# A change to a kernel

A Trainium2 kernel in Tile for eight cores. Each change is traced through the code before it is run; then its result is given, and at the end why.

## The inputs

From the reference program:

~~~python
kernel_name = 'mk_xattn_ffn_d1_seqx_r8_7f13d6'
~~~

The reference program's inputs, by name, type and shape, before any split over the cores:

~~~text
x: bfloat16 [8, 256, 256]
ctx_512: bfloat16 [8, 1601, 64]
L0_xattn_Wq: bfloat16 [2048, 256]
L0_xattn_w_kc_q: bfloat16 [16, 128, 192]
L0_xattn_w_kc_kv: bfloat16 [16, 128, 64]
L0_xattn_W_qr: bfloat16 [16, 192, 64]
L0_xattn_W_kr: bfloat16 [16, 64, 64]
L0_xattn_Wo: bfloat16 [256, 2048]
L0_ffn_in_gamma: bfloat16 [256]
L0_ffn_in_beta: bfloat16 [256]
L0_ffn_agg_w: bfloat16 [256, 256]
L0_ffn_agg_b: bfloat16 [256]
L0_ffn_pn_gamma: bfloat16 [256]
L0_ffn_pn_beta: bfloat16 [256]
L0_ffn_d1_w: bfloat16 [256, 1024]
L0_ffn_d1_b: bfloat16 [1024]
L0_ffn_d2_w: bfloat16 [1024, 256]
L0_ffn_d2_b: bfloat16 [256]
L0_ffn_bc_w: bfloat16 [256, 256]
L0_ffn_bc_b: bfloat16 [256]
L0_ffn_gate_w: bfloat16 [256, 256]
L0_ffn_gate_b: bfloat16 [256]
L0_ffn_out_gamma: bfloat16 [256]
L0_ffn_out_beta: bfloat16 [256]
~~~

## The kernel

This version passes the check below.

~~~python
import contextlib
import numpy as np
import ml_dtypes
from concourse import mybir, bass
F32 = mybir.dt.float32
BF = mybir.dt.bfloat16
I32 = mybir.dt.int32
AF = mybir.ActivationFunctionType
ALU = mybir.AluOpType
AX = mybir.AxisListType
W8 = ("core_a", "core_b", "hbm")
NCH = 13
SUM_LO, SUM_HI = 1e-30, 1e30
ERF_A = [0.00022905065861350646, 0.0034082910107109506, 0.050955695062380861, 0.18520832239976145, 1.128379143519084]
ERF_B = [-1.1791602954361697e-7, 2.3547966471313185e-5, 0.0010179625278914885, 0.014070470171167667, 0.11098505178285362, 0.49746925110067538, 1.0]
def input_shard_spec():
    return {
        "x": (W8, None, None),
        "ctx_512": (W8, None, None),
        "L0_xattn_Wq": (W8, None),
        "L0_xattn_w_kc_q": (W8, None, None),
        "L0_xattn_w_kc_kv": (W8, None, None),
        "L0_xattn_W_qr": (W8, None, None),
        "L0_xattn_W_kr": (W8, None, None),
        "L0_xattn_Wo": (None, W8),
    }
def _tables():
    inv = 1.0 / 10000.0 ** (np.arange(0, 64, 2, dtype=np.float32) / np.float32(64))
    t = np.arange(1601, dtype=np.float32)
    fr = t[:, None] * inv[None, :]
    sin = np.repeat(np.sin(fr), 2, axis=-1)
    cos = np.repeat(np.cos(fr), 2, axis=-1)
    sgn = np.concatenate([-np.ones(32), np.ones(32)]).astype(np.float32)
    sin = sin * sgn[None]
    ct = np.zeros((128, NCH, 64), np.float32)
    st = np.zeros((128, NCH, 64), np.float32)
    mk = np.zeros((128, NCH), np.float32)
    for p in range(123):
        ct[p] = cos[p * 13:(p + 1) * 13]
        st[p] = sin[p * 13:(p + 1) * 13]
        mk[p] = 1
    ct[123, 11:13] = cos[1599:1601]
    st[123, 11:13] = sin[1599:1601]
    mk[123, 11:13] = 1
    a = np.concatenate([ct[:, :4].reshape(128, -1), st[:, :4].reshape(128, -1), mk], axis=1)
    b = np.concatenate([ct[:, 4:].reshape(128, -1), st[:, 4:].reshape(128, -1)], axis=1)
    return a.astype(ml_dtypes.bfloat16), b.astype(ml_dtypes.bfloat16)
def _pad_mask():
    m = np.zeros((1, NCH, 128), np.float32)
    m[0, :, 123:] = -1e30
    m[0, 11:13, 123] = 0
    o = np.zeros((128, 7, 128), np.float32)
    o[0] = m[0, 0::2]
    o[64, :6] = m[0, 1::2]
    return o.reshape(128, 896).astype(ml_dtypes.bfloat16)
def kernel(tc, ins, outs):
    nc = tc.nc
    V, A, T, G, S = nc.vector, nc.scalar, nc.tensor, nc.gpsimd, nc.sync
    g = lambda n: ins["L0_xattn_" + n]
    f = lambda n: ins["L0_ffn_" + n]
    x, ctx, out = ins["x"], ins["ctx_512"], outs[0]
    ta, tb_ = _tables()
    tabA_d = nc.inline_tensor(ta, name="ropeA")
    tabB_d = nc.inline_tensor(tb_, name="ropeB")
    idn = np.zeros((128, 130), np.float32)
    idn[:, :128] = np.eye(128)
    idn[127, 128] = 1
    neg_d = nc.inline_tensor(_pad_mask(), name="padmask")
    id_d = nc.inline_tensor(idn.astype(ml_dtypes.bfloat16), name="ident")
    ET = mybir.EngineType
    RG = [list(range(8))]
    with contextlib.ExitStack() as es:
        cst = es.enter_context(tc.sbuf_pool(name="cst", bufs=1))
        wk = es.enter_context(tc.sbuf_pool(name="wk", bufs=2))
        pp = es.enter_context(tc.sbuf_pool(name="pp", bufs=3))
        psS = es.enter_context(tc.psum_pool(name="psS", bufs=2))
        psA = es.enter_context(tc.psum_pool(name="psA", bufs=1))
        psM = es.enter_context(tc.psum_pool(name="psM", bufs=1))
        psZ = es.enter_context(tc.psum_pool(name="psZ", bufs=1))
        es.enter_context(tc.manual_schedule(engines={ET.PE, ET.DVE, ET.Activation, ET.Pool, ET.SP}))
        def c(name, shape, dt=BF):
            return cst.tile(shape, dt, name=name, tag=name)
        def w(name, shape, dt=F32):
            return wk.tile(shape, dt, name=name, tag=name)
        def pm(name, shape, dt=F32):
            return psM.tile(shape, dt, name=name, tag="m")
        def pz(name, shape, dt=F32):
            return psZ.tile(shape, dt, name=name, tag="z")
        def pS(name, shape, dt=F32):
            return psS.tile(shape, dt, name=name, tag="S")
        aall = c("aall", [128, 8, 256])
        nall = c("nall", [128, 8, 256])
        gall = c("gall", [128, 8, 256])
        evs = [c("every%d" % st, [128, 8, 258 - 2 * st]) for st in range(2)]
        evf = c("everyf", [128, 8, 512])
        cc = es.enter_context(tc.collective(replica_groups=RG, shared_outs=[aall[:], nall[:], gall[:], evs[0][:], evs[1][:], evf[:]], sems=6))
        s0, s1, s2 = cc.sems[0], cc.sems[1], cc.sems[4]
        ident = c("ident_sb", [128, 130])
        wq = c("wq", [128, 2, 256])
        wkq = c("wkq", [128, 2, 192])
        wqr = c("wqr", [96, 2, 2, 64])
        wkr = c("wkr", [64, 2, 64])
        wkv = c("wkv", [128, 2, 64])
        wo = c("wo", [128, 2, 256])
        xs = c("xs", [128, 2, 256])
        kv = c("kv", [128, NCH, 64])
        tabA = c("tabA", [128, 512 + NCH])
        tabB = c("tabB", [128, 9 * 128])
        warm = c("warm", [128, 512])
        nhalf = c("nhalf", [128, 1], F32)
        onesc = c("onesc", [128, 1])
        V.memset(warm[:], 0.0)
        V.memset(kv[96:128], 0.0)
        V.memset(nhalf[:], -0.5)
        G.memset(onesc[:], 1.0)
        S.dma_start(out=xs[:], in_=x[0, :, :].rearrange("(t p) d -> p t d", p=128))
        S.dma_start(out=wq[:], in_=g("Wq")[:, :].rearrange("(h k) d -> k h d", h=2))
        S.dma_start(out=wkq[:], in_=g("w_kc_q")[:, :, :].rearrange("h k q -> k h q"))
        S.dma_start(out=ident[:], in_=id_d[:, :])
        for a in range(2):
            S.dma_start(out=wqr[:, a], in_=g("W_qr")[:, 96 * a:96 * a + 96, :].rearrange("h q r -> q h r"))
        S.dma_start(out=wkr[:], in_=g("W_kr")[:, :, :].rearrange("h d r -> d h r"))
        ctxv = ctx[0, 0:1599, :].rearrange("(p c) d -> p c d", c=NCH)
        S.dma_start(out=kv[0:123, 0:4], in_=ctxv[:, 0:4, :])
        S.dma_start(out=tabA[:], in_=tabA_d[:, :])
        S.dma_start(out=kv[0:123, 4:13], in_=ctxv[:, 4:13, :])
        S.dma_start(out=kv[123:124, 11:13, :], in_=ctx[0:1, 1599:1601, :])
        S.dma_start(out=tabB[:], in_=tabB_d[:, :])
        S.dma_start(out=wkv[:], in_=g("w_kc_kv")[:, :, :].rearrange("h k d -> k h d"))
        S.dma_start(out=wo[:], in_=g("Wo")[:, :].rearrange("(t p) k -> p t k", p=128))
        gw = c("gw", [128, 2, 256])
        S.dma_start(out=gw[:], in_=f("gate_w")[:, :].rearrange("(c p) n -> p c n", p=128))
        prm = c("prm", [20, 128])
        r0 = 0
        for nm, n in (("in_gamma", 2), ("in_beta", 2), ("agg_b", 2), ("pn_gamma", 2), ("pn_beta", 2), ("d2_b", 2), ("d1_b", 8)):
            S.dma_start(out=prm[r0:r0 + n, :], in_=f(nm)[:].rearrange("(c p) -> c p", p=128))
            r0 += n
        prmT = c("prmT", [128, 20], F32)
        ing, inb, aggb, png, pnb, d2b = [prmT[:, 2 * i:2 * i + 2] for i in range(6)]
        d1b = prmT[:, 12:20]
        def ldb(name):
            t = c("b_" + name, [128, 256])
            S.dma_start(out=t[:], in_=f(name)[:].partition_broadcast(128))
            return t
        aggw = c("aggw", [128, 2, 256])
        S.dma_start(out=aggw[:], in_=f("agg_w")[:, :].rearrange("(c p) n -> p c n", p=128))
        d1w = c("d1w", [128, 2, 1024])
        S.dma_start(out=d1w[:], in_=f("d1_w")[:, :].rearrange("(c p) n -> p c n", p=128))
        d2w = c("d2w", [128, 8, 256])
        S.dma_start(out=d2w[:], in_=f("d2_w")[:, :].rearrange("(j p) n -> p j n", p=128))
        bcw = c("bcw", [128, 2, 256])
        S.dma_start(out=bcw[:], in_=f("bc_w")[:, :].rearrange("(c p) n -> p c n", p=128))
        bcb, gb, og, ob = [ldb(n) for n in ("bc_b", "gate_b", "out_gamma", "out_beta")]
        idf = ident[:, 0:128]
        accs = [psA.tile([128, 512], F32, name="acc%d" % i, tag="acc%d" % i) for i in range(2)]
        def fill(n):
            for _ in range(n):
                T.matmul(accs[0][:], lhsT=warm[:, 0:128], rhs=warm[:], start=True, stop=True)
        fill(6)
        xn = c("xn", [128, 2, 256])
        mvx = c("mvx", [128, 2, 2], F32)
        stx = c("stx", [128, 2, 6], F32)
        rsx = c("rsx", [128, 2], F32)
        eps5 = c("eps5", [128, 1], F32)
        for t in range(2):
            V.bn_stats(stx[:, t, :], xs[:, t, :])
        for t in range(2):
            V.bn_aggr(mvx[:, t, :], stx[:, t, :])
        V.tensor_scalar(rsx[:], mvx[:, :, 1], 1e-5, None, ALU.add)
        G.tensor_tensor(rsx[:], rsx[:], nhalf[:].to_broadcast([128, 2]), ALU.pow)
        kvr = c("kvr", [128, NCH, 66])
        kvp = c("kvp", [128, 14, 64])
        tmp = c("tmp", [128, NCH, 64])
        tmp2 = c("tmp2", [128, NCH, 64])
        kvT = c("kvT", [128, 7, 128])
        q = c("q", [128, 8, 512])
        def rope(c0, c1, tab, base, n_):
            off = (c0 - base) * 64
            m_ = (c1 - c0) * 64
            cos = tab[:, off:off + m_].rearrange("p (c d) -> p c d", d=64)
            sin = tab[:, n_ * 64 + off:n_ * 64 + off + m_].rearrange("p (c d) -> p c d", d=64)
            V.tensor_tensor(tmp[:, c0:c1, 0:32], kv[:, c0:c1, 32:64], sin[:, :, 0:32], ALU.mult)
            V.tensor_tensor(tmp[:, c0:c1, 32:64], kv[:, c0:c1, 0:32], sin[:, :, 32:64], ALU.mult)
            V.tensor_tensor(tmp2[:, c0:c1, :], kv[:, c0:c1, :], cos, ALU.mult)
            V.tensor_tensor(kvp[:, c0:c1, :], tmp[:, c0:c1, :], tmp2[:, c0:c1, :], ALU.add)
        def kvtrans(k0, k1, pool):
            pk = pool("pkv", [128, k1 - k0, 128], BF)
            for k in range(k0, k1):
                T.transpose(pk[:, k - k0, :], kvp[:, 2 * k:2 * k + 2, :].rearrange("p c d -> p (c d)"), idf)
            V.tensor_copy(kvT[:, k0:k1, :], pk[:])
        pt1 = pz("pt1", [96, 2, 256])
        pt2 = pm("pt2", [96, 2, 256])
        for a, pt in ((0, pt1), (1, pt2)):
            for h in range(2):
                T.matmul(pt[:, h, :], lhsT=wkq[:, h, 96 * a:96 * a + 96], rhs=wq[:, h, :], start=(h == 0), stop=True, skip_group_check=True)
        tt_ = c("tt_", [96, 2, 2, 256])
        A.copy(tt_[:, 0], pt1[:])
        for t in range(2):
            V.tensor_scalar(xn[:, t, :], xs[:, t, :], mvx[:, t, 0:1], rsx[:, t:t + 1], ALU.subtract, ALU.mult)
        pw = pS("pw", [128, 256], BF)
        for a in range(2):
            T.transpose(pw[:, 96 * a:96 * a + 96], wqr[:, a].rearrange("q h r -> q (h r)"), ident[0:96, 0:96])
        T.transpose(pw[:, 192:256], wkr[:].rearrange("d h r -> d (h r)"), ident[0:64, 0:64])
        wT = c("wT", [128, 256])
        V.tensor_copy(wT[:], pw[:])
        A.copy(tt_[:, 1, 0], pt2[:, 0])
        V.tensor_copy(tt_[:, 1, 1], pt2[:, 1])
        px = pS("px", [128, 2, 256], BF)
        for t in range(2):
            for dc in range(2):
                T.transpose(px[:, dc, t * 128:(t + 1) * 128], xn[:, t, dc * 128:(dc + 1) * 128], idf)
        pb0, pb1 = pz("pb0", [96, 2, 64]), pm("pb1", [96, 2, 64])
        pbs = [pb0, pb1]
        bT = c("bT", [96, 2, 2, 64])
        for a in range(2):
            for h in range(2):
                T.matmul(pbs[h][:, a, :], lhsT=wT[64 * h:64 * h + 64, 96 * a:96 * a + 96], rhs=wT[64 * h:64 * h + 64, 192:256],
                         start=(a == 0), stop=True, skip_group_check=True)
        A.copy(bT[:, 0], pb0[:])
        V.tensor_copy(bT[:, 1], pb1[:])
        fill(1)
        xnT = c("xnT", [128, 2, 256])
        A.copy(xnT[:, 0], px[:, 0])
        V.tensor_copy(xnT[:, 1], px[:, 1])
        pa = pz("pa", [128, 2, 2, 64])
        n = 0
        for h in range(2):
            for dc in range(2):
                for a in range(2):
                    T.matmul(pa[:, dc, h, :], lhsT=tt_[:, a, h, dc * 128:(dc + 1) * 128], rhs=bT[:, h, a, :],
                             start=(n == 0), stop=(a == 1), skip_group_check=True)
                    n += 1
        amine = c("amine", [128, 2, 2, 64])
        A.copy(amine[:], pa[:])
        rope(0, 4, tabA, 0, 4)
        fill(1)
        kvtrans(0, 2, pm)
        pq = pz("pq0", [128, 2, 256])
        n = 0
        for h in range(2):
            for dc in range(2):
                for du in range(2):
                    T.matmul(pq[64 * du:64 * du + 64, h ^ du, :], lhsT=amine[:, dc, h, :], rhs=xnT[:, dc, :],
                             start=(n == 0), stop=(dc == 1), skip_group_check=True)
                n += 1
        fill(1)
        qv = q[:, 0, :].rearrange("p (t h s) -> p t h s", t=2, h=2)
        pqv = pq[:].rearrange("p h (t s) -> p t h s", t=2)
        A.copy(qv[:, 0], pqv[:, 0])
        V.tensor_copy(qv[:, 1], pqv[:, 1])
        nmine = c("nmine", [128, 256])
        gmine = c("gmine", [128, 256])
        aprm = c("aprm", [128, 8, 2, 2, 64])
        nn = c("nn", [128, 8, 512])
        items = []
        for gi in range(8):
            order = list(range(13)) if gi % 2 == 0 else [13] + list(range(12))
            for n, ch in enumerate(order):
                items.append((gi, ch, n == 0, n == 12))
        steps = [items[i:i + 2] for i in range(0, len(items), 2)]
        def scores(k):
            sp = pS("sp", [128, 2, 512])
            for hf, (gi, ch, _, _) in enumerate(steps[k]):
                T.matmul(sp[:, hf, :], lhsT=kvT[64 * hf:64 * hf + 64, ch // 2, :], rhs=q[64 * hf:64 * hf + 64, gi, :], start=True, stop=True)
            return sp
        sps = {0: scores(0), 1: scores(1)}
        rope(4, 8, tabB, 4, 9)
        rope(8, 13, tabB, 4, 9)
        V.tensor_copy(kvp[:, 13, :], kvp[:, 12, :])
        fill(1)
        kvtrans(2, 4, pm)
        fill(1)
        i0 = cc.remote_dma_broadcast_einops(aall[:], amine[:].rearrange("p a h d -> p (a h d)"), remote_sem=s0, repeat="R p f -> S p R f")
        G.tensor_copy(kvr[:, 0:4, 0:64], kvp[:, 0:4, :])
        G.tensor_copy(kvr[:, 0:NCH, 64:65], tabA[:, 512:512 + NCH].unsqueeze(2))
        pid = G.partition_id()
        slots = [None] + [((pid + j) & 7) for j in range(1, 8)]
        ctxT = c("ctxT", [128, 8, 256])
        ctxl = c("ctxl", [128, 8])
        ql = c("ql", [128, 8, 2])
        xT = c("xT", [128, 2, 256])
        gwc = c("gwc", [128, 2, 256])
        hbc = c("hbc", [128, 256], F32)
        hbcb = c("hbcb", [128, 256])
        onesb = c("onesb", [128, 128])
        ones = c("ones", [128, 128], F32)
        s6s = [c("s6_%d" % i, [128, 9], F32) for i in range(2)]
        woT = c("woT", [128, 2, 256])
        def g_setup():
            cc.wait_inc(s0, i0, acquire=[aall[:]])
            for j in range(1, 8):
                G.tensor_copy(aprm[:, j], aall[:, bass.ds(slots[j], 1), :].rearrange("p o (a h d) -> p (o a) h d", a=2, h=2))
            kvtrans(4, 7, pm)
            yield
            pw_ = pz("pwo", [128, 2, 256], BF)
            for h in range(2):
                for t in range(2):
                    T.transpose(pw_[:, h, t * 128:(t + 1) * 128], wo[:, t, h * 128:(h + 1) * 128], idf)
            V.tensor_copy(woT[:], pw_[:])
            yield
            pn = pz("pn", [128, 256])
            for h in range(2):
                T.matmul(pn[h * 64:(h + 1) * 64, :], lhsT=wkv[:, h, :], rhs=woT[:, h, :], start=True, stop=True, skip_group_check=True)
            V.tensor_copy(nmine[:], pn[:])
            i1 = cc.remote_dma_broadcast_einops(nall[:], nmine[:], remote_sem=s1, repeat="R p f -> S p R f")
            G.tensor_copy(nn[:, 0, 0:256], nmine[:])
            cc.wait_inc(s1, i1, acquire=[nall[:]])
            for j in range(1, 8):
                G.tensor_copy(nn[:, j, 0:256], nall[:, bass.ds(slots[j], 1), :].rearrange("p o n -> p (o n)"))
            yield
            pp_ = pz("pprm", [128, 20], BF)
            T.transpose(pp_[:], prm[:], ident[0:20, 0:20])
            V.tensor_copy(prmT[:], pp_[:])
            V.memset(ones[:], 1.0 / 256.0)
            for s6 in s6s:
                V.memset(s6[:], 0.0)
            V.memset(s6s[1][:, 5:6], 2e-6)
            gb2 = c("gb2", [128, 2, 2])
            V.tensor_copy(gb2[:, :, 0], png)
            V.tensor_copy(gb2[:, :, 1], pnb)
            yield
            pcb = pz("pcb", [128, 8, 2])
            n = 0
            for j in range(8):
                for ci in range(2):
                    T.matmul(pcb[:, j, :], lhsT=d1w[:, ci, j * 128:(j + 1) * 128], rhs=gb2[:, ci, :],
                             start=(n == 0), stop=(ci == 1), skip_group_check=True)
                    n += 1
            V.tensor_copy(csn[:], pcb[:, :, 0])
            V.tensor_tensor(bbn[:], pcb[:, :, 1], d1b, ALU.add)
            yield
        csn = c("csn", [128, 8], F32)
        bbn = c("bbn", [128, 8], F32)
        tg = c("tg", [128, 2])
        rsum = c("rsum", [128, 8, 4], F32)
        oks = c("oks", [128, 2, 32], F32)
        okb = c("okb", [128, 1])
        flag = c("flag", [1, 1], I32)
        def g_setup2():
            V.memset(onesb[:], 1.0 / 256.0)
            pnt = pz("pnt", [128, 2, 2, 64])
            for dc in range(2):
                for h in range(2):
                    T.matmul(pnt[:, dc, h, :], lhsT=woT[:, h, dc * 128:(dc + 1) * 128], rhs=wkv[:, h, :], start=(dc + h == 0), stop=True, skip_group_check=True)
            nT = c("nT", [128, 2, 128])
            V.tensor_copy(nT[:], pnt[:].rearrange("p a h d -> p a (h d)"))
            yield
            pcm = pz("pcm", [128, 256])
            for dc in range(2):
                T.matmul(pcm[:], lhsT=onesb[:], rhs=gw[:, dc, :], start=(dc == 0), stop=(dc == 1))
            for dc in range(2):
                V.tensor_tensor(gwc[:, dc, :], gw[:, dc, :], pcm[:], ALU.subtract)
            yield
            pxr = pz("pxr", [128, 2, 256], BF)
            for t in range(2):
                for dc in range(2):
                    T.transpose(pxr[:, dc, t * 128:(t + 1) * 128], xs[:, t, dc * 128:(dc + 1) * 128], idf)
            V.tensor_copy(xT[:], pxr[:])
            yield
            png_ = pz("png_", [128, 256])
            for dc in range(2):
                T.matmul(png_[:], lhsT=nT[:, dc, :], rhs=gwc[:, dc, :], start=(dc == 0), stop=(dc == 1))
            V.tensor_copy(gmine[:], png_[:])
            i2 = cc.remote_dma_broadcast_einops(gall[:], gmine[:], remote_sem=s2, repeat="R p f -> S p R f")
            G.tensor_copy(nn[:, 0, 256:512], gmine[:])
            yield
            cc.wait_inc(s2, i2, acquire=[gall[:]])
            for j in range(1, 8):
                G.tensor_copy(nn[:, j, 256:512], gall[:, bass.ds(slots[j], 1), :].rearrange("p o n -> p (o n)"))
            yield
        def g_q():
            for j in range(1, 8):
                if j == 1:
                    pq = pz("pq", [128, 2, 256])
                    n = 0
                    for h in range(2):
                        for dc in range(2):
                            for du in range(2):
                                T.matmul(pq[64 * du:64 * du + 64, h ^ du, :], lhsT=aprm[:, j, dc, h, :], rhs=xnT[:, dc, :],
                                         start=(n == 0), stop=(dc == 1), skip_group_check=True)
                            n += 1
                    V.tensor_copy(q[:, j, :].rearrange("p (t h s) -> p h t s", t=2, h=2), pq[:].rearrange("p h (t s) -> p h t s", t=2))
                    yield
                    continue
                pq = pz("pq", [128, 256])
                for dc in range(2):
                    T.matmul(pq[:], lhsT=aprm[:, j, dc].rearrange("p h d -> p (h d)"), rhs=xnT[:, dc, :], start=(dc == 0), stop=(dc == 1))
                if j < 4:
                    qd = q[:, j, :].rearrange("p (t h s) -> p t h s", t=2, h=2)
                    V.tensor_copy(qd[:, :, 0], pq[:].rearrange("p (t s) -> p t s", t=2))
                else:
                    g0, sl = 4 + (j - 4) // 2, j % 2
                    qd = q[:, g0:g0 + 3:2, sl * 256:(sl + 1) * 256].rearrange("p t (h s) -> p t h s", h=2)
                    for st in range(2):
                        V.tensor_copy(qd[:, 1 - st, 0], pq[:, st * 128:(st + 1) * 128])
                S.dma_start(out=qd[64:128, :, 1], in_=qd[0:64, :, 0])
                S.dma_start(out=qd[0:64, :, 1], in_=qd[64:128, :, 0])
                yield
        def g_chain():
            plq = pm("plq", [128, 8])
            n = 0
            for j in range(8):
                for dc in range(2):
                    src = amine[:, dc] if j == 0 else aprm[:, j, dc]
                    T.matmul(plq[:, j:j + 1], lhsT=src.rearrange("p h d -> p (h d)"), rhs=xnT[:, dc, 255:256],
                             start=(n == 0), stop=(dc == 1), skip_group_check=True)
                    n += 1
            for h in range(2):
                V.tensor_copy(ql[64 * h:64 * h + 64, :, h], plq[64 * h:64 * h + 64, :])
            S.dma_start(out=ql[64:128, :, 0], in_=ql[0:64, :, 0])
            S.dma_start(out=ql[0:64, :, 1], in_=ql[64:128, :, 1])
            yield
            pls = [pm("pl0", [128, 7, 16]), pz("pl1", [128, 7, 16])]
            for k in range(13):
                hf = k % 2
                T.matmul(pls[hf][:, k // 2, :], lhsT=kvT[64 * hf:64 * hf + 64, k // 2, :], rhs=ql[64 * hf:64 * hf + 64].rearrange("p j h -> p (j h)"),
                         start=(k < 2), stop=True, skip_group_check=True)
            yield
            pl = [c("pl_0", [128, 7, 16]), c("pl_1", [128, 6, 16])]
            A.activation(pl[0][:], pls[0][:], AF.Exp)
            A.activation(pl[1][:], pls[1][:, 0:6, :], AF.Exp)
            pol = pm("pol", [16, 65])
            for k in range(NCH):
                T.matmul(pol[:], lhsT=pl[k % 2][:, k // 2, :], rhs=kvr[:, k, 0:65], start=(k == 0), stop=(k == NCH - 1))
            rl = c("rl", [16, 1], F32)
            V.reciprocal(rl[:], pol[:, 64:65])
            cl = c("cl", [16, 2, 64])
            for du in range(2):
                V.tensor_scalar(cl[:, du, :], pol[:, 0:64], rl[:], None, ALU.mult)
            yield
            pcl = pm("pcl", [128, 16], BF)
            T.transpose(pcl[:], cl[:].rearrange("p a d -> p (a d)"), ident[0:16, 0:16])
            pclv = pcl[:].rearrange("p (g h) -> p g h", h=2)
            V.tensor_copy(ctxl[0:64, :], pclv[0:64, :, 0])
            V.tensor_copy(ctxl[64:128, :], pclv[64:128, :, 1])
            yield
            yield from g_thought(lambda r: ctxl[:, r:r + 1])
        def g_step(th, upd):
            ps = pm("pst", [128, 24])
            T.matmul(ps[:, 0:9], lhsT=ones[:], rhs=s6s[1][:], start=True, stop=True, skip_group_check=True)
            for j in range(8):
                for ci in range(2):
                    T.matmul(ps[:, 16 + j:17 + j], lhsT=d1w[:, ci, j * 128:(j + 1) * 128], rhs=tg[:, ci:ci + 1],
                             start=False, stop=(ci == 1), skip_group_check=True)
            mm = w("mm", [128, 3])
            V.tensor_reduce(mm[:], ps[:, 0:9].rearrange("p (a b) -> p a b", b=3), AX.X, ALU.add)
            thb = w("thb", [128, 2])
            V.tensor_tensor(thb[:], th, d2b, ALU.add)
            nv = w("nv", [128, 1])
            V.scalar_tensor_tensor(nv[:], mm[:, 0:1], mm[:, 2:3], mm[:, 1:2], ALU.mult, ALU.add)
            rs = w("rsn", [128, 1])
            G.tensor_tensor(rs[:], nv[:], nhalf[:], ALU.pow)
            hm = w("hm", [128, 8])
            V.scalar_tensor_tensor(hm[:], csn[:], mm[:, 2:3], ps[:, 16:24], ALU.mult, ALU.add)
            yield
            B = lambda nm: w(nm, [128, 8])
            hh, e, u = B("hh"), B("e"), B("u")
            V.scalar_tensor_tensor(hh[:], hm[:], rs[:], bbn[:], ALU.mult, ALU.add)
            V.tensor_scalar(e[:], hh[:], 0.7071067811865476, 3.7439211627767994, ALU.mult, ALU.min)
            V.tensor_scalar(e[:], e[:], -3.7439211627767994, None, ALU.max)
            V.tensor_tensor(u[:], e[:], e[:], ALU.mult)
            yield
            u2, u4 = B("u2"), B("u4")
            qa, qb, qc, pA, pB = B("qa"), B("qb"), B("qc"), B("pA"), B("pB")
            b0, b1, b2, b3, b4, b5, b6 = ERF_B[::-1]
            a0, a1, a2, a3, a4 = ERF_A[::-1]
            TS = lambda o, i_, m_, a_: V.tensor_scalar(o[:], i_[:], m_, a_, ALU.mult, ALU.add)
            V.tensor_tensor(u2[:], u[:], u[:], ALU.mult)
            TS(qb, u, b3, b2)
            TS(qc, u, b5, b4)
            TS(pB, u, a3, a2)
            V.tensor_tensor(u4[:], u2[:], u2[:], ALU.mult)
            V.tensor_tensor(qb[:], qb[:], u2[:], ALU.mult)
            V.scalar_tensor_tensor(qc[:], u2[:], b6, qc[:], ALU.mult, ALU.add)
            V.scalar_tensor_tensor(pB[:], u2[:], a4, pB[:], ALU.mult, ALU.add)
            TS(qa, u, b1, b0)
            TS(pA, u, a1, a0)
            yield
            V.tensor_tensor(qc[:], qc[:], u4[:], ALU.mult)
            V.tensor_tensor(pB[:], pB[:], u2[:], ALU.mult)
            V.tensor_tensor(qa[:], qa[:], qb[:], ALU.add)
            V.tensor_tensor(pA[:], pA[:], pB[:], ALU.add)
            V.tensor_tensor(qa[:], qa[:], qc[:], ALU.add)
            V.tensor_tensor(pA[:], pA[:], e[:], ALU.mult)
            V.reciprocal(qa[:], qa[:])
            hx = B("hx")
            V.tensor_scalar(hx[:], hh[:], 0.5, None, ALU.mult)
            V.tensor_tensor(pA[:], pA[:], qa[:], ALU.mult)
            hb_ = w("hb_", [128, 8], BF)
            V.scalar_tensor_tensor(hb_[:], pA[:], 1.0, hx[:], ALU.add, ALU.mult)
            yield
            pd = pm("pd", [128, 2])
            n = 0
            for co in range(2):
                for j in range(8):
                    T.matmul(pd[:, co:co + 1], lhsT=d2w[:, j, co * 128:(co + 1) * 128], rhs=hb_[:, j:j + 1],
                             start=(n == 0), stop=(j == 7), skip_group_check=True)
                    n += 1
            V.tensor_tensor(th, pd[:], thb[:], ALU.add)
            upd()
        def g_thought(col, slow=False):
            pxl = pm("pxl", [128, 2])
            for co in range(2):
                T.matmul(pxl[:, co:co + 1], lhsT=xs[:, 1, co * 128:(co + 1) * 128], rhs=ident[:, 128:129],
                         start=(co == 0), stop=False, skip_group_check=True)
            if slow:
                with tc.For_i(0, 8, 1) as r:
                    for co in range(2):
                        T.matmul(pxl[:, co:co + 1], lhsT=nn[:, bass.ds(r, 1), co * 128:(co + 1) * 128].rearrange("p o n -> p (o n)"), rhs=col(r),
                                 start=False, stop=False, skip_group_check=True)
            else:
                for co in range(2):
                    for r in range(8):
                        T.matmul(pxl[:, co:co + 1], lhsT=nn[:, r, co * 128:(co + 1) * 128], rhs=col(r),
                                 start=False, stop=(r == 7), skip_group_check=True)
            xl = s6s[0][:, 0:2]
            V.tensor_copy(xl, pxl[:])
            V.tensor_tensor(s6s[0][:, 3:5], xl, xl, ALU.mult)
            V.tensor_scalar(s6s[0][:, 6:8], xl, -1.0, None, ALU.mult)
            yield
            ps = pm("pst", [128, 9])
            T.matmul(ps[:], lhsT=ones[:], rhs=s6s[0][:], start=True, stop=True)
            mm = w("mm", [128, 3])
            V.tensor_reduce(mm[:], ps[:].rearrange("p (a b) -> p a b", b=3), AX.X, ALU.add)
            nv = w("nv", [128, 1])
            V.scalar_tensor_tensor(nv[:], mm[:, 0:1], mm[:, 2:3], mm[:, 1:2], ALU.mult, ALU.add)
            yl = c("yl", [128, 2], F32)
            V.tensor_scalar(yl[:], xl, mm[:, 0:1], None, ALU.subtract)
            V.tensor_scalar(nv[:], nv[:], 1.0 + 1e-6, 1e-11, ALU.mult, ALU.add)
            rs = w("rsn", [128, 1])
            G.tensor_tensor(rs[:], nv[:], nhalf[:], ALU.pow)
            V.tensor_tensor(yl[:], yl[:], ing, ALU.mult)
            zb = c("zb", [128, 2])
            yield
            V.scalar_tensor_tensor(zb[:], yl[:], rs[:], inb, ALU.mult, ALU.add)
            yield
            pth = pm("pth", [128, 2])
            for co in range(2):
                for ci in range(2):
                    T.matmul(pth[:, co:co + 1], lhsT=aggw[:, ci, co * 128:(co + 1) * 128], rhs=zb[:, ci:ci + 1],
                             start=(co + ci == 0), stop=(ci == 1), skip_group_check=True)
            th = s6s[1][:, 0:2]
            def upd():
                V.tensor_tensor(tg[:], th, png, ALU.mult)
                V.tensor_tensor(s6s[1][:, 3:5], th, th, ALU.mult)
                V.tensor_scalar(s6s[1][:, 6:8], th, -1.0, None, ALU.mult)
            V.tensor_tensor(th, pth[:], aggb, ALU.add)
            upd()
            if slow:
                with tc.For_i(0, 4, 1):
                    for _ in g_step(th, upd):
                        pass
            else:
                for step in range(4):
                    yield
                    yield from g_step(th, upd if step < 3 else lambda: None)
            thx = c("thx", [128, 2, 128])
            V.tensor_copy(thx[:], th.unsqueeze(2).to_broadcast([128, 2, 128]))
            yield
            pb = pm("pb", [128, 256])
            for ci in range(2):
                T.matmul(pb[:], lhsT=thx[:, ci, :], rhs=bcw[:, ci, :], start=(ci == 0), stop=(ci == 1))
            V.tensor_tensor(hbc[:], pb[:], bcb[:], ALU.add)
            V.tensor_scalar(hbc[:], hbc[:], 0.5, None, ALU.mult)
            V.tensor_copy(hbcb[:], hbc[:])
            yield
        def finish_group(gi):
            av = accs[gi % 2][:, 0:260].rearrange("p (b d) -> p b d", d=65)
            V.reciprocal(rsum[:, gi], av[:, :, 64])
            cn = w("cn", [128, 4, 64], BF)
            V.tensor_tensor(cn[:], av[:, :, 0:64], rsum[:, gi].unsqueeze(2).to_broadcast([128, 4, 64]), ALU.mult)
            return cn
        def do_finish(gi, cn):
            pt = (pz if gi < 3 else pm)("pt", [128, 2, 128], BF)
            for k in range(2):
                T.transpose(pt[:, k, :], cn[:, 2 * k:2 * k + 2, :].rearrange("p a d -> p (a d)"), idf)
            if gi < 4:
                V.tensor_copy(ctxT[:, gi, :].rearrange("p (a d) -> p a d", a=2), pt[:])
            else:
                st = 1 if gi < 6 else 0
                sl = 4 + 2 * (gi % 2)
                V.tensor_copy(ctxT[:, sl:sl + 2, st * 128:(st + 1) * 128], pt[:])
        pzt = {}
        def zslots(st, lo, hi):
            if st not in pzt:
                pzt[st] = pz("pzt", [128, 512])
                z = pzt[st]
                T.matmul(z[:, 0:256], lhsT=idf, rhs=xs[:, st, :], start=True, stop=False, skip_group_check=True)
                for dc in range(2):
                    T.matmul(z[:, 256:512], lhsT=xT[:, dc, st * 128:(st + 1) * 128], rhs=gwc[:, dc, :], start=False, stop=False, skip_group_check=True)
            z = pzt[st]
            for r in range(lo, hi):
                T.matmul(z[:], lhsT=ctxT[:, r, st * 128:(st + 1) * 128], rhs=nn[:, r, :], start=False, stop=(r == 7), skip_group_check=True)
        def g_tail(st, slow=None):
            z = pzt[st]
            mv = w("mv", [128, 2])
            s_ = w("st_", [128, 6])
            V.bn_stats(s_[:], z[:, 0:256])
            V.bn_aggr(mv[:], s_[:])
            rs = w("rs", [128, 1])
            V.tensor_scalar(rs[:], mv[:, 1:2], 1e-5, None, ALU.add)
            G.tensor_tensor(rs[:], rs[:], nhalf[:], ALU.pow)
            if st == 0 and slow is None:
                sv = rsum[:].rearrange("p g b -> p (g b)")
                V.tensor_scalar(oks[:, 0], sv, SUM_HI, None, ALU.is_le)
                V.scalar_tensor_tensor(oks[:, 1], sv, SUM_LO, oks[:, 0], ALU.is_ge, ALU.mult)
                V.tensor_reduce(okb[:], oks[:, 1], AX.X, ALU.min)
            yield
            xc = w("xc", [128, 256])
            V.tensor_scalar(xc[:], z[:, 0:256], mv[:, 0:1], None, ALU.subtract)
            zz = w("zz", [128, 256])
            V.scalar_tensor_tensor(zz[:], z[:, 256:512], rs[:], gb[:], ALU.mult, ALU.add)
            yield
            xb = w("xb", [128, 256])
            V.tensor_tensor(xb[:], z[:, 0:256], ob[:], ALU.add)
            yb = w("yb", [128, 256])
            V.scalar_tensor_tensor(yb[:], xc[:], rs[:], hbc[:], ALU.mult, ALU.add)
            yield
            tz = w("tz", [128, 256], BF)
            A.activation(tz[:], zz[:], AF.Tanh, scale=0.5)
            o = w("o", [128, 256])
            ot = w("ot", [128, 256], BF)
            V.tensor_tensor(ot[:], tz[:], hbcb[:], ALU.mult)
            V.tensor_tensor(o[:], ot[:], yb[:], ALU.add)
            yield
            s2 = w("st_", [128, 6])
            V.bn_stats(s2[:], o[:])
            m2 = w("mv", [128, 2])
            V.bn_aggr(m2[:], s2[:])
            r2 = w("rs", [128, 1])
            V.tensor_scalar(r2[:], m2[:, 1:2], 1e-6, None, ALU.add)
            G.tensor_tensor(r2[:], r2[:], nhalf[:], ALU.pow)
            yield
            wv = w("wv", [128, 256])
            V.scalar_tensor_tensor(wv[:], o[:], m2[:, 0:1], og[:], ALU.subtract, ALU.mult)
            fin = w("fin%d" % st, [128, 258 - 2 * st], BF) if slow is None else slow[:, st]
            if st == 0 and slow is None:
                V.tensor_copy(fin[:, 256:258], okb[:].to_broadcast([128, 2]))
            V.scalar_tensor_tensor(fin[:, 0:256], wv[:], r2[:], xb[:], ALU.mult, ALU.add)
            if slow is not None:
                yield
                return
            sm = cc.sems[2 + st]
            inc = cc.remote_dma_broadcast_einops(evs[st][:], fin[:], remote_sem=sm, repeat="R p f -> S p R f")
            cc.wait_inc(sm, inc, acquire=[evs[st][:]])
            S.dma_start(out=out[:, st * 128:(st + 1) * 128, :].rearrange("r p f -> p r f"), in_=evs[st][:, :, 0:256])
            yield
        def g_z(st, lst):
            for lo, hi in lst:
                zslots(st, lo, hi)
                yield
        cns = {}
        G.tensor_copy(kvr[:, 4:8, 0:64], kvp[:, 4:8, :])
        G.tensor_copy(kvr[:, 8:13, 0:64], kvp[:, 8:13, :])
        gens = {"S": g_setup(), "U": g_setup2(), "q": g_q(), "c": g_chain(),
                "z": g_z(1, [(0, 0), (0, 2), (2, 4), (4, 6), (6, 8)]), "t": g_tail(1),
                "y": g_z(0, [(0, 0), (0, 2), (2, 4), (4, 6)])}
        table = {
            0: "S", 1: "S", 2: "q", 3: "S", 4: "c", 5: "q", 6: "S", 7: "q", 8: "c", 9: "c", 10: "cT0", 11: "cq", 12: "c",
            13: "q", 14: "qc", 15: "cS", 16: "qc", 17: "T1c", 18: "cc", 21: "c", 22: "Uc", 23: "T2c", 24: "cc",
            26: "U", 27: "c", 28: "Uc", 29: "Uc", 30: "ccU", 31: "zT3", 32: "z", 33: "c", 34: "c", 35: "T4c", 36: "cc",
            38: "z", 39: "c", 40: "T5", 41: "zc", 42: "z", 43: "t", 44: "t", 45: "t", 46: "ty", 47: "ty", 48: "tT6", 49: "y", 50: "y",
        }
        def pv_item(k, P, i):
            gi, ch, first, last = steps[k][i]
            kc = 12 if ch == 13 else ch
            for b in range(4):
                ab = b ^ i
                T.matmul(accs[gi % 2][:, ab * 65:ab * 65 + 65], lhsT=P[:, i, b * 128:(b + 1) * 128], rhs=kvr[:, kc, 0:65],
                         start=(first and b == 0), stop=last, skip_group_check=True)
            if last:
                cns[gi] = finish_group(gi)
        def side(k):
            ops = iter(table.get(k, ""))
            for ch_ in ops:
                if ch_ == "T":
                    gi = int(next(ops))
                    do_finish(gi, cns[gi])
                else:
                    next(gens[ch_])
        for k in range(len(steps)):
            P = pp.tile([128, 2, 512], BF, name="P", tag="P")
            sp = sps.pop(k)
            A.activation(P[:], sp[:], AF.Exp)
            if k + 2 < len(steps):
                sps[k + 2] = scores(k + 2)
            pv_item(k, P, 0)
            pv_item(k, P, 1)
            side(k)
        for _ in gens["y"]:
            pass
        do_finish(7, cns[7])
        for n_, g_ in gens.items():
            left = sum(1 for _ in g_)
            assert left == 0, (n_, left)
        zslots(0, 6, 8)
        for _ in g_tail(0):
            pass
        okr = c("okr", [128, 1])
        V.tensor_reduce(okr[:], evs[0][:, :, 256], AX.X, ALU.min)
        pf = pm("pf", [1, 1])
        T.matmul(pf[:], lhsT=okr[:], rhs=onesc[:], start=True, stop=True)
        V.tensor_scalar(flag[:], pf[:], 127.5, None, ALU.is_lt)
        bad = nc.values_load(flag[0:1, 0:1], min_val=0, max_val=1)
        with tc.If(bad > 0, preferred_fallthrough_block=False):
            negm = c("negm", [128, 7 * 128])
            S.dma_start(out=negm[:], in_=neg_d[:, :])
            one1 = c("one1", [128, 128])
            V.memset(one1[:], 1.0)
            cnB = c("cnB", [128, 2, 64])
            ctxG = c("ctxG", [128, 16, 128])
            qF = c("qF", [128, 2, 128])
            qB = c("qB", [128, 128])
            PF = c("PF", [128, NCH, 128])
            PT = c("PT", [128, NCH, 128])
            mxs = c("mxs", [128, 4], F32)
            qflat = q[:].rearrange("p g n -> p (g n)")
            with tc.For_i(0, 16, 1) as it:
                for b in range(2):
                    V.tensor_copy(qF[0:64, b], qflat[0:64, bass.ds(it * 256 + b * 128, 128)])
                    V.tensor_copy(qF[64:128, 1 - b], qflat[64:128, bass.ds(it * 256 + b * 128, 128)])
                with tc.For_i(0, 2, 1) as b:
                    V.tensor_copy(qB[:], qF[:, bass.ds(b, 1), :].rearrange("p o s -> p (o s)"))
                    ss = [pS("sA", [128, 8, 128]), pS("sB", [128, 8, 128])]
                    for hf in range(2):
                        n_, R_ = 7 - hf, slice(64 * hf, 64 * hf + 64)
                        for lo, hi in ((0, 4), (4, n_)):
                            o_ = ss[hf][:, lo:hi, :].rearrange("p c l -> p (c l)")
                            T.matmul(o_, lhsT=one1[R_, :], rhs=negm[R_, lo * 128:hi * 128], start=True, stop=False)
                            T.matmul(o_, lhsT=qB[R_, :], rhs=kvT[R_, lo:hi, :].rearrange("p c l -> p (c l)"), start=False, stop=True)
                        V.tensor_reduce(mxs[:, hf:hf + 1], ss[hf][:, 0:n_].rearrange("p c l -> p (c l)"), AX.X, ALU.max)
                    V.tensor_tensor(mxs[:, 2:3], mxs[:, 0:1], mxs[:, 1:2], ALU.max)
                    V.tensor_scalar(mxs[:, 2:3], mxs[:, 2:3], -1.0, None, ALU.mult)
                    A.activation(PF[:, 0:7], ss[0][:, 0:7], AF.Exp, bias=mxs[:, 2:3])
                    A.activation(PF[:, 7:13], ss[1][:, 0:6], AF.Exp, bias=mxs[:, 2:3])
                    tA, tB = pm("tA", [128, 8, 128], BF), pz("tB", [128, 8, 128], BF)
                    for ch in range(NCH):
                        T.transpose((tA, tB)[ch // 8][:, ch % 8, :], PF[:, ch, :], idf)
                    V.tensor_copy(PT[:, 0:8], tA[:])
                    V.tensor_copy(PT[:, 8:13], tB[:, 0:5])
                    for ch in range(NCH):
                        T.matmul(accs[0][:, 0:65], lhsT=PT[:, ch, :], rhs=kvr[:, 2 * ch if ch < 7 else 2 * ch - 13, 0:65], start=(ch == 0), stop=(ch == NCH - 1))
                    V.reciprocal(mxs[:, 3:4], accs[0][:, 64:65])
                    V.tensor_scalar(cnB[:, bass.ds(b, 1), :].rearrange("p o d -> p (o d)"), accs[0][:, 0:64], mxs[:, 3:4], None, ALU.mult)
                pt = pm("pt", [128, 128], BF)
                T.transpose(pt[:], cnB[:].rearrange("p b d -> p (b d)"), idf)
                V.tensor_copy(ctxG[:, bass.ds(it, 1), :].rearrange("p o s -> p (o s)"), pt[:])
            ctxF = c("ctxF", [128, 8, 256])
            V.tensor_copy(ctxF[:, 0:4, :], ctxG[:, 0:8, :].rearrange("p (g t) s -> p g (t s)", t=2))
            for st in range(2):
                V.tensor_copy(ctxF[:, 4:8, st * 128:(st + 1) * 128], ctxG[:, 12 - 4 * st:16 - 4 * st, :])
            for _ in g_thought(lambda r: ctxF[:, bass.ds(r, 1), 255:256].rearrange("p o s -> p (o s)"), slow=True):
                pass
            pzt.clear()
            finF = c("finF", [128, 2, 256])
            for st in (1, 0):
                zslots(st, 0, 0)
                with tc.For_i(0, 8, 1) as r:
                    T.matmul(pzt[st][:], lhsT=ctxF[:, bass.ds(r, 1), st * 128:(st + 1) * 128].rearrange("p o s -> p (o s)"),
                             rhs=nn[:, bass.ds(r, 1), :].rearrange("p o n -> p (o n)"), start=False, stop=False, skip_group_check=True)
                for _ in g_tail(st, slow=finF):
                    pass
            iF = cc.remote_dma_broadcast_einops(evf[:], finF[:].rearrange("p t d -> p (t d)"), remote_sem=cc.sems[5], repeat="R p f -> S p R f")
            cc.wait_inc(cc.sems[5], iF, acquire=[evf[:]])
            for st in range(2):
                S.dma_start(out=out[:, st * 128:(st + 1) * 128, :].rearrange("r p f -> p r f"), in_=evf[:, :, st * 256:(st + 1) * 256])
~~~

## The check

Each version is built for the chip and then run in the instruction-level simulator with its race detector on. The run must end, and the outputs must be finite and agree with the reference within bounds. A version can fail by a data race, a semaphore race, a deadlock, NaN or inf, wrong values, a read of memory that it has not written, or a refusal by the build. The simulator fills memory that was never written with NaN and refuses most reads of bytes that still belong to an earlier tile. Tile gives a tile its slot at its first write; tiles of one tag take their slots in the order in which the code first writes them, while other ready work may be reordered; a deadlock over slots is found when the kernel is built. The race detector takes semaphore waits and drains, with what follows from them, as order. Queue order serves between TensorE's matmuls and transposes, except in the row-tile case below; on another engine it does not order a compute instruction's write after an earlier compute instruction's read, whatever the distance. It also counts as data races, when nothing orders them, two engines on one PSUM bank and 32-partition quadrant, reads included; two matmuls from different row tiles of one tiling mode into one bank and quadrant; and two Pool instructions in which different Q7 cores both read or both write the same 16 partitions, the cores being counted from each operand's start partition. A wait on an engine's compute instruction covers its earlier compute instructions. Most reads of SBUF or PSUM bytes last written under another tensor's name are refused, padding included.

## Change 1, to the kernel above

~~~diff
--- before.py
+++ after.py
@@ -438,7 +438,7 @@
         def g_step(th, upd):
             ps = pm("pst", [128, 24])
             T.matmul(ps[:, 0:9], lhsT=ones[:], rhs=s6s[1][:], start=True, stop=True, skip_group_check=True)
-            for j in range(8):
+            for j in range(4):
                 for ci in range(2):
                     T.matmul(ps[:, 16 + j:17 + j], lhsT=d1w[:, ci, j * 128:(j + 1) * 128], rhs=tg[:, ci:ci + 1],
                              start=False, stop=(ci == 1), skip_group_check=True)
@@ -450,8 +450,15 @@
             V.scalar_tensor_tensor(nv[:], mm[:, 0:1], mm[:, 2:3], mm[:, 1:2], ALU.mult, ALU.add)
             rs = w("rsn", [128, 1])
             G.tensor_tensor(rs[:], nv[:], nhalf[:], ALU.pow)
+            yield
+            ph = pz("ph", [128, 4])
+            for j in range(4, 8):
+                for ci in range(2):
+                    T.matmul(ph[:, j - 4:j - 3], lhsT=d1w[:, ci, j * 128:(j + 1) * 128], rhs=tg[:, ci:ci + 1],
+                             start=(j + ci == 4), stop=(ci == 1), skip_group_check=True)
             hm = w("hm", [128, 8])
-            V.scalar_tensor_tensor(hm[:], csn[:], mm[:, 2:3], ps[:, 16:24], ALU.mult, ALU.add)
+            V.scalar_tensor_tensor(hm[:, 0:4], csn[:, 0:4], mm[:, 2:3], ps[:, 16:20], ALU.mult, ALU.add)
+            V.scalar_tensor_tensor(hm[:, 4:8], csn[:, 4:8], mm[:, 2:3], ph[:], ALU.mult, ALU.add)
             yield
             B = lambda nm: w(nm, [128, 8])
             hh, e, u = B("hh"), B("e"), B("u")
@@ -653,13 +660,13 @@
         G.tensor_copy(kvr[:, 4:8, 0:64], kvp[:, 4:8, :])
         G.tensor_copy(kvr[:, 8:13, 0:64], kvp[:, 8:13, :])
         gens = {"S": g_setup(), "U": g_setup2(), "q": g_q(), "c": g_chain(),
-                "z": g_z(1, [(0, 0), (0, 2), (2, 4), (4, 6), (6, 8)]), "t": g_tail(1),
-                "y": g_z(0, [(0, 0), (0, 2), (2, 4), (4, 6)])}
+                "z": g_z(1, [(0, 0)] + [(i, i + 1) for i in range(8)]), "t": g_tail(1),
+                "y": g_z(0, [(0, 0)] + [(i, i + 1) for i in range(6)])}
         table = {
-            0: "S", 1: "S", 2: "q", 3: "S", 4: "c", 5: "q", 6: "S", 7: "q", 8: "c", 9: "c", 10: "cT0", 11: "cq", 12: "c",
-            13: "q", 14: "qc", 15: "cS", 16: "qc", 17: "T1c", 18: "cc", 21: "c", 22: "Uc", 23: "T2c", 24: "cc",
-            26: "U", 27: "c", 28: "Uc", 29: "Uc", 30: "ccU", 31: "zT3", 32: "z", 33: "c", 34: "c", 35: "T4c", 36: "cc",
-            38: "z", 39: "c", 40: "T5", 41: "zc", 42: "z", 43: "t", 44: "t", 45: "t", 46: "ty", 47: "ty", 48: "tT6", 49: "y", 50: "y",
+            0: "S", 1: "S", 2: "q", 3: "S", 4: "c", 5: "q", 6: "S", 7: "q", 8: "c", 9: "c", 10: "c", 11: "cq", 12: "cq",
+            13: "qT0", 14: "cS", 15: "c", 16: "c", 17: "T1cc", 18: "cc", 20: "q", 21: "c", 22: "cU", 23: "T2cc", 24: "cc",
+            26: "U", 27: "c", 28: "cU", 29: "Ucc", 30: "ccU", 31: "zT3", 32: "z", 33: "c", 34: "c", 35: "T4cc", 36: "zcc", 37: "z",
+            38: "z", 39: "c", 40: "T5z", 41: "c", 42: "z", 43: "z", 44: "z", 45: "t", 46: "t", 47: "t", 48: "ty", 49: "tT6", 50: "ty",
         }
         def pv_item(k, P, i):
             gi, ch, first, last = steps[k][i]
~~~

### Trace

**Step 1, the hunks.**
- Hunk 1 (`g_step`, first loop): the d1 matmuls into `ps` run only for j = 0..3, columns 16..19 of `pst` (psM, tag "m").
- Hunk 2 (`g_step`): a new `yield` after the Pool pow, a new PSUM tile `ph` [128, 4] from `pz` (psZ, tag "z"), eight matmuls for j = 4..7, and `hm` written in halves from `ps[:, 16:20]` and `ph`.
- Hunk 3 (`gens`): "z" becomes 9 segments and "y" 7, one slot of `nn` at a time.
- Hunk 4 (`table`): "c", "q", "S", "T", "U", "z", "t", "y" are placed anew.

**Step 2, PSUM slots.** psS has 2 slots of [128, 2, 512] F32, 4096 bytes or 2 banks each: 4 banks. psA has acc0 and acc1: 2. psM and psZ have bufs=1, one bank each. The sum is 8 banks, all of PSUM. Hence tags "m" and "z" hold one live tile each. A tile's slot returns only after its last accessor.

**Step 3, the arithmetic of the split.** `ph[:, j - 4:j - 3]` gives columns 0..3 for j = 4..7. `start=(j + ci == 4)` holds only at j=4, ci=0, the first matmul in that bank. Later columns find their written bits clear and overwrite; ci=1 adds. In `ps`, the `ones` matmul has start=True and columns 16..19 follow with start=False. Both `hm` halves have one PSUM tensor and SBUF scalars, which VectorE allows. The slow path also calls `g_step`, but its generator is drained whole. The values are right, so what remains is lifetimes.

**Step 4, numbering the "c" segments.** Segments by `next`: 1 `ql`, 2 `pls`, 3 `cl`, 4 `ctxl`, 5 `xl`, 6 `yl`, 7 `zb`, 8 `pth` and `upd`. Step s of the thought loop then takes `pst` at 9+6s, `ph` and `hm` at 10+6s, `hh` at 11+6s, the polynomials at 12+6s and 13+6s, and `pd` at 14+6s. So `pst` is written in 9, 15, 21, 27 and `ph` in 10, 16, 22, 28. Segment 32 is the last `pd` with `thx`, and 33 is `pb`.

**Step 5, placing them by the table.** 4: 1; 8: 2; 9: 3; 10: 4; 11: 5; 12: 6; 14: 7; 15: 8; 16: 9; 17: 10, 11; 18: 12, 13; 21: 14; 22: 15; 23: 16, 17; 24: 18, 19; 27: 20; 28: 21; 29: 22, 23; 30: 24, 25; 33: 26; 34: 27; 35: 28, 29; 36: 30, 31; 39: 32; 41: 33. The total of 33 matches the 33 yields.

**Step 6, does anything take tag "m" between `pst` and its new late read?** `ps[:, 16:20]` is now read one segment after `pst` is written.
- s=0: `pst` at table step 16, read at 17 in "T1cc". T1 runs `do_finish(1)`, and `(pz if gi < 3 else pm)` picks pz. No "m" tile intervenes.
- s=1: written at 22, read at 23, "cU" then "T2cc". U and T2 both use pz. Clean.
- s=2: written at 28, read at 29. U's `pxr` and `png_` are pz. Clean.
- s=3: written at 34 (segment 27), read at 35 in "T4cc". T4 comes first, and gi=4 picks `pm`. `pt` is therefore first written while `pst` still has `ps[:, 16:20]` unread.

`pt`'s transposes wait for the release of `pst`. That release needs the `hm` instruction, which is traced after `V.tensor_copy(ctxT[:, sl:sl + 2, ...], pt[:])` on VectorE. All five engines are under `manual_schedule`, and VectorE's queue is strict FIFO, as the Trainium skill's PSUM page says. The copy waits for the transposes, the transposes for `pst`, and `pst` for an instruction behind the copy. That is a cycle.

**Step 7, does anything hold tag "z" when `ph` is written?** "z" first runs at 31: `zslots(1, 0, 0)` allocates `pzt[1]` and writes it with `T.matmul(z[:, 0:256], ...)`. Its accumulation continues at 32, 36, 37, 38, 40, 42, 43, 44, and `g_tail(1)` reads it from 45 to 47.
- `ph` at 17, 23 and 29 precedes 31; the intervening z tiles (`pt`, `pcm`, `pxr`, `png_`) each finish inside a segment.
- `ph` of s=3 is at 35. It needs the only "z" slot, held by `pzt[1]`. That tile's remaining writes (r = 1..7) are TensorE matmuls issued after `ph`'s.

Under `manual_schedule` TensorE matmuls keep program order, so `ph` waits for accesses queued behind it. This second cycle does not depend on the first. In the earlier version the thought step touched only tag "m", so the long hold of "z" did no harm.

**Step 8, would reordering save it?** T4's cycle could in principle loosen if `hm` moved ahead of the copy, but `hm[:, 4:8]` also needs `ph`. For `ph`, slot order follows first writes in code: `pzt[1]`, then `ph`. Its matmuls would have to fall behind those for r = 1..7 and the tail's reads. Slots r = 4, 5 need T4's copy, hence `pt`, hence `pst` released, hence `hm[:, 0:4]`, which does not need `ph`. `manual_schedule` names PE, DVE, Activation, Pool and SP, so the code order stands.

**Step 9, the remaining hunks.** "q" has 7 calls (2, 5, 7, 11, 12, 13, 20); group 4's scores are issued at 24 and group 5's at 30, both after 20. "S" has 5, the last at 14, ahead of `csn`'s read at 17. "U" has 5, ending at 30 before `gwc` and `nn` serve z. "z" has 9: r=4 at 40 follows T4, and r=6 at 43 follows T5 at 40. `cn` uses two slots: cn2 arises at 19 after T0 at 13, cn4 at 32 after T3 at 31, cn6 at 45 after T5. `pzt[0]` starts at 48 after "t" has made its fourth call, and the last read of `z` is in the third. None of these breaks.

**Step 10, weighing.** Two slot cycles meet at table step 35: T4's `pt` against the unread `pst` on tag "m", then `ph` against the open `pzt[1]` on tag "z". Both are certain in code order, and both precede any numeric result. No race or wrong value was found. The forecast is a deadlock over slots, found at build.

Verdict before the run: it deadlocks (chance of passing: 3 in 100).

### Result

The version deadlocked.

~~~text
concourse.bass_interp.DeadlockException: Deadlock detected!
Tile pt_1365 (needed by I-1366, InstMatmult from kernel.py::583) is waiting for a slot of tag 'm' of pool 'psM' (bufs=1); all of that tag's slots are held by pst_1334.
If the tiles on a line above must be live at the same time, raise bufs= for their tag or give some of them another tag.
Core 0, ins I-1367, InstMatmult from kernel.py::583 deadlocked waiting for instruction I-1366, InstMatmult from kernel.py::583 to start in instruction I-1367
Core 0, ins I-1368, InstTensorCopy from kernel.py::589 deadlocked waiting for instruction I-1367, InstMatmult from kernel.py::583 to complete in instruction I-1368
Core 0, ins I-1368, InstTensorCopy from kernel.py::589 deadlocked waiting for instruction I-1366, InstMatmult from kernel.py::583 to complete in instruction I-1368
Core 0, ins I-1370, InstMatmult from kernel.py::457 deadlocked waiting for instruction I-1367, InstMatmult from kernel.py::583 to start in instruction I-1370
Core 0, ins I-1371, InstMatmult from kernel.py::457 deadlocked waiting for instruction I-1370, InstMatmult from kernel.py::457 to start in instruction I-1371
Core 0, ins I-1372, InstMatmult from kernel.py::457 deadlocked waiting for instruction I-1371, InstMatmult from kernel.py::457 to start in instruction I-1372
Core 0, ins I-1374, InstMatmult from kernel.py::457 deadlocked waiting for instruction I-1373, InstMatmult from /opt
~~~

## Trying a fix

Step 6 found this: pt_1365 is T4's `pt`, waiting for tag 'm' of psM held by pst_1334, whose `ps[:, 16:20]` is still unread. Step 7's tag "z" cycle, unnamed here, needs mending too. T4 must follow segment 28, and `ph` must leave "z".

~~~diff
--- before.py
+++ after.py
@@ -452,12 +452,11 @@
             G.tensor_tensor(rs[:], nv[:], nhalf[:], ALU.pow)
             yield
-            ph = pz("ph", [128, 4])
             for j in range(4, 8):
                 for ci in range(2):
-                    T.matmul(ph[:, j - 4:j - 3], lhsT=d1w[:, ci, j * 128:(j + 1) * 128], rhs=tg[:, ci:ci + 1],
-                             start=(j + ci == 4), stop=(ci == 1), skip_group_check=True)
+                    T.matmul(ps[:, 16 + j:17 + j], lhsT=d1w[:, ci, j * 128:(j + 1) * 128], rhs=tg[:, ci:ci + 1],
+                             start=False, stop=(ci == 1), skip_group_check=True)
             hm = w("hm", [128, 8])
             V.scalar_tensor_tensor(hm[:, 0:4], csn[:, 0:4], mm[:, 2:3], ps[:, 16:20], ALU.mult, ALU.add)
-            V.scalar_tensor_tensor(hm[:, 4:8], csn[:, 4:8], mm[:, 2:3], ph[:], ALU.mult, ALU.add)
+            V.scalar_tensor_tensor(hm[:, 4:8], csn[:, 4:8], mm[:, 2:3], ps[:, 20:24], ALU.mult, ALU.add)
             yield
             B = lambda nm: w(nm, [128, 8])
@@ -666,5 +665,5 @@
             0: "S", 1: "S", 2: "q", 3: "S", 4: "c", 5: "q", 6: "S", 7: "q", 8: "c", 9: "c", 10: "c", 11: "cq", 12: "cq",
             13: "qT0", 14: "cS", 15: "c", 16: "c", 17: "T1cc", 18: "cc", 20: "q", 21: "c", 22: "cU", 23: "T2cc", 24: "cc",
-            26: "U", 27: "c", 28: "cU", 29: "Ucc", 30: "ccU", 31: "zT3", 32: "z", 33: "c", 34: "c", 35: "T4cc", 36: "zcc", 37: "z",
+            26: "U", 27: "c", 28: "cU", 29: "Ucc", 30: "ccU", 31: "zT3", 32: "z", 33: "c", 34: "c", 35: "cT4c", 36: "zcc", 37: "z",
             38: "z", 39: "c", 40: "T5z", 41: "c", 42: "z", 43: "z", 44: "z", 45: "t", 46: "t", 47: "t", 48: "ty", 49: "tT6", 50: "ty",
         }
~~~

At 35, segment 28 makes the last read of `pst` before T4 writes `pt`; segment 29 touches no PSUM. The thought step leaves tag "z" alone. Columns 20..23 have clear bits after the `ones` matmul, so start=False overwrites, then adds. The new risk is TensorE writing the bank that the `mm` reduction reads, but Tile orders that pair. T4 still precedes r=4 at 40. A fault elsewhere in the new table remains possible. Chance of passing: 88 in 100.

The patched version passed the check.

The run confirms that the patched version passes the check; it was not run on a chip. The patch cures both slot conflicts and keeps the two-part d1 product and the finer "z" and "y" segments. It gives up the separate `ph` bank: the matmuls for j = 4..7 now wait for the `mm` reduction's read of `ps`. The `table` hunk and the hunks that drop `ph` were not tested apart, so neither is proven alone.

## Why change 1 failed

A tag with `bufs=1` has one slot, and a tile keeps it until its last access. This comes from the code and the message. No instruction that the last access waits for, directly or through others, may need that slot for a later tile. `manual_schedule` fixes the order on TensorE and VectorE. Before the change `pst` was written and last read within one call of "c", so it was never live across a "T", and the thought step took no "z" tile.

On a chip. The build stops while the instructions are being ordered, so no program exists and nothing reaches a chip.

The trace in hindsight. The forecast was right. Step 6 decided it, resting on step 5's map, which recounts to 33 segments.

One false item, step 7: "the intervening z tiles (`pt`, `pcm`, `pxr`, `png_`)" leaves out `pq`, which "q" allocates at 20, and `pnt`, which U's first call allocates at 22. Both end inside their segments, so the conclusion stands.

Step 7's second cycle, `ph` at 35 against `pzt[1]`, follows from the code but is not in the printed message and was not run alone. The patched version does not have it, since `ph` is gone. The first result settles only the build stop.

To carry over. When a `yield` is added between a PSUM tile's write and its last read, list for each call everything the table runs in the gap and check its pool tags against the held slot; do the same for any new tile on a tag with bufs=1.
